# Feed-forward, context attention and top-8 routed expert layers over four batches

A Trainium2 kernel in Tile, and a series of changes to it. Each change is traced through the code, then its result is given.

The kernel runs a dense feed-forward layer over 16 row tiles of 128 tokens, then attention over a context, then a mixture of experts that sends each token to eight of them. In the attention phase a Python loop over `step` staggers `norm_q`, `scores`, `readout`, `choose` and `place_rows`, each one tile behind the one before it. `load_ctx` puts keys and values into single-slot tags of `big` and `big3` for even batches, or of `ctx2` for odd ones. `place_rows` works out list positions on the Tensor and Vector engines and writes token numbers into the DRAM tile `il_d` by eight indirect DMAs per tile; the expert phase then gathers rows by those lists. Semaphore waits come from the recorded reads and writes of each tile, and a slot passes to the next tile of its tag only when every access to the old tile is done.

## The inputs

The reference program's inputs, by name, type and shape:

~~~text
x: float32 [4, 512, 512]
ctx_2048: float32 [4, 1024, 512]
mask_BxS2_bk0: bool [4, 1024]
L0_xattn_decay: float32 []
L0_xattn_W_in: float32 [512, 512]
L0_xattn_b_in: float32 [512]
L0_xattn_W_out: float32 [512, 512]
L0_xattn_b_out: float32 [512]
L0_xattn_gamma: float32 [512]
L0_xattn_beta: float32 [512]
L0_ffn_SU_ug: float32 [512]
L0_ffn_SU_dp: float32 [2048]
L0_ffn_Wscale_ug: float32 [4096]
L0_ffn_Wscale_dp: float32 [512]
L0_ffn_W_up: float32 [2048, 512]
L0_ffn_W_gate: float32 [2048, 512]
L0_ffn_W_down: float32 [512, 2048]
L1_ffn_gate_kernel: float32 [512, 32]
L1_ffn_gate_proj: float32 [32, 512, 192]
L1_ffn_up_proj: float32 [32, 512, 192]
L1_ffn_down_proj: float32 [32, 192, 512]
~~~

## The kernel

This version passes the check below. Parts that the changes do not touch are left out, as marked.

~~~python
import math
from contextlib import ExitStack
import concourse.bass as bass
import concourse.tile as tile
from concourse import mybir
from concourse.masks import make_identity, make_upper_triangular
from concourse._compat import with_exitstack
F32 = mybir.dt.float32
I32 = mybir.dt.int32
U8 = mybir.dt.uint8
AF = mybir.ActivationFunctionType
ALU = mybir.AluOpType
AX = mybir.AxisListType
PSUM = bass.MemoryType.PSUM
DRAM = bass.MemoryType.DRAM
P = 128
EPS = 1e-5
NEG = 1e30
TOP_K = 8
EARLY = 6
ER = 2
CUT = 11
FIXED = (
# ... lines 24 to 28 left out
SPARE = 1024
LW = 16
def most_extra(tokens: int, experts: int) -> int:
    pairs, least = tokens * TOP_K, min(t * q for t, q in FIXED)
    return max(
        min(m * -(-(tokens - least) // P), (pairs - m * least + m * (P - 1)) // P)
        for m in range(1, experts + 1)
    )
@with_exitstack
def kernel_body(
# ... lines 39 to 57 left out
    w_down_t: bass.AP,
    router: bass.AP,
    w_gu: bass.AP,
    w_dn: bass.AP,
    hadamard: bass.AP,
    out: bass.AP,
):
    nc = tc.nc
    B, S, D = x.shape
    M = cn.shape[1]
    FF = w_up_t.shape[1]
    E, MI, _ = w_dn.shape
    NT = B * S
    NTT = NT // P
    TPB = S // P
    DC = D // P
    MC = M // P
    FC = FF // P
    NX = most_extra(NT, E)
    LS = NT + 272
    BL = P * SPARE // LW
    IL = -(-(E * LS + P) // BL) * BL
    XW = D + E
    xf = x.rearrange("b s d -> (b s) d")
    of = out.rearrange("b s d -> (b s) d")
    const = ctx.enter_context(tc.tile_pool(name="const", bufs=1))
    small = ctx.enter_context(tc.tile_pool(name="small", bufs=8))
    big = ctx.enter_context(tc.tile_pool(name="big", bufs=1))
    layers = ctx.enter_context(ExitStack())
    lay = layers.enter_context(tc.tile_pool(name="lay", bufs=1))
    dram = ctx.enter_context(tc.tile_pool(name="dram", bufs=1, space=DRAM))
    xn_d = dram.tile([NT + SPARE, XW], F32, name="xn_d")
    xa_d = dram.tile([CUT * P + P, XW], F32, name="xa_d")
    il_d = dram.tile([IL, LW], I32, name="il_d")
    xe_d = dram.tile([1, NX], I32, name="xe_d")
    xi_d = dram.tile([P, NX], I32, name="xi_d")
    hot_d = dram.tile([NX, E], F32, name="hot_d")
    ident = const.tile([P, P], F32, name="ident")
    make_identity(nc, ident)
    ones = const.tile([P, P], F32, name="ones")
    nc.vector.memset(ones, 1.0)
    eps_t = const.tile([P, 1], F32, name="eps_t")
    nc.vector.memset(eps_t, EPS)
    x_sb = lay.tile([P, NTT, D], F32, name="x_sb")
    def blank_rows():
        room = x_sb[:, NTT - TPB :, :].rearrange("p t d -> p (t d)")
        zeros = room[:, :XW]
        nc.gpsimd.memset(zeros, 0.0)
        fill = room[:, SPARE : 2 * SPARE].bitcast(I32)
        some = SPARE // P
        nc.gpsimd.iota(
            fill.rearrange("p (n f w) -> p n f w", f=some, w=LW),
            pattern=[[0, SPARE // LW // some], [1, some], [0, LW]],
            base=NT,
            channel_multiplier=some,
        )
        for i in range(SPARE // P):
# ... lines 115 to 121 left out
    def load_x(b):
        return nc.sync.dma_start(
            out=x_sb[:, b * TPB : (b + 1) * TPB, :],
            in_=xf[b * S : (b + 1) * S, :].rearrange("(c p) d -> p c d", p=P),
        )
    def ln_stats(src):
        st = small.tile([P, 6], F32, tag="st", name="st")
        nc.vector.bn_stats(st, src)
        mv = small.tile([P, 2], F32, tag="mv", name="mv")
        nc.vector.bn_aggr(mv, st)
        sd = small.tile([P, 1], F32, tag="sd", name="sd")
        nc.scalar.activation(sd, mv[:, 1:2], AF.Sqrt, bias=eps_t)
        rstd = small.tile([P, 1], F32, tag="rstd", name="rstd")
        nc.vector.reciprocal(rstd, sd)
        nmr = small.tile([P, 1], F32, tag="nmr", name="nmr")
# ... lines 137 to 140 left out
    def normalize(dst, src):
        _, rstd, nmr = ln_stats(src)
        nc.scalar.activation(dst, src, AF.Identity, bias=nmr, scale=rstd)
    def transpose_to(ps_pool, src, dst):
        n = src.shape[1] // P
        ps = ps_pool.tile([P, 512], F32, tag="tr", name="tr")
        for c in range(n):
            nc.tensor.transpose(
                ps[:, c * P : (c + 1) * P], src[:, c * P : (c + 1) * P], ident
            )
        nc.scalar.copy(dst, ps[:, : n * P].rearrange("p (c t) -> p c t", t=P))
    with tc.tile_pool(name="ffw", bufs=1) as ffw, tc.tile_pool(
        name="fwork", bufs=2
    ) as fwork, tc.tile_pool(name="fh", bufs=4) as fh, tc.tile_pool(
        name="ps_dn", bufs=1, space=PSUM
    ) as ps_dn:
        zero = ctx.enter_context(ExitStack())
        f0 = zero.enter_context(tc.tile_pool(name="f0", bufs=1))
        ps_gu = zero.enter_context(tc.tile_pool(name="ps_gu", bufs=3, space=PSUM))
        ps_t0 = zero.enter_context(tc.tile_pool(name="ps_t0", bufs=1, space=PSUM))
        HS, HB = S // 2, TPB // 2
        def wide(i, n, w):
            return big.tile([P, n, w], F32, tag=f"big{i}", name=f"big{i}")
# ... lines 164 to 168 left out
        kp = ffw.tile([1, 1], F32, name="kp")
        nc.scalar.dma_start(out=kp, in_=decay)
        load_x(0)
        def load_cn(dst, b, c0, n):
            nc.sync.dma_start(
                out=dst,
                in_=cn[b, c0 * P : (c0 + n) * P, :].rearrange("(c p) d -> p c d", p=P),
            )
        def load_square(dst, w):
            nc.sync.dma_start(out=dst, in_=w.rearrange("(c p) e -> p c e", p=P))
# ... lines 179 to 184 left out
        b_in_t = f0.tile([B - 1, D], F32, name="b_in_t")
        nc.sync.dma_start(out=b_in_t, in_=b_in.partition_broadcast(B - 1))
        b_out_t = f0.tile([P, D], F32, name="b_out_t")
        nc.sync.dma_start(out=b_out_t, in_=b_out.partition_broadcast(P))
        gamma_t = ffw.tile([P, D], F32, name="gamma_t")
        nc.sync.dma_start(out=gamma_t, in_=gamma.partition_broadcast(P))
        su_t = ffw.tile([P, D], F32, name="su_t")
        nc.sync.dma_start(out=su_t, in_=su_ug.partition_broadcast(P))
        sud_t = ffw.tile([P, FC], F32, name="sud_t")
        nc.sync.dma_start(out=sud_t, in_=su_dp)
        wsu_t = ffw.tile([P, 2 * FC], F32, name="wsu_t")
        nc.sync.dma_start(out=wsu_t, in_=ws_ug)
        wgu = ffw.tile([P, 2, DC, FF], F32, name="wgu")
        wgt, wup = wgu[:, 0, :, :], wgu[:, 1, :, :]
        wdn = ffw.tile([P, FC, D], F32, name="wdn")
# ... lines 200 to 211 left out
        wsd_t = ffw.tile([P, D], F32, name="wsd_t")
        nc.sync.dma_start(out=wsd_t, in_=ws_dp.partition_broadcast(P))
        def rstd_of(sd):
            rstd = small.tile([P, 1], F32, tag="rstd", name="rstd")
            nc.vector.reciprocal(rstd, sd)
            return rstd
        def stats(src):
            st = small.tile([P, 6], F32, tag="st", name="st")
            nc.vector.bn_stats(st, src)
            mv = small.tile([P, 2], F32, tag="mv", name="mv")
            nc.vector.bn_aggr(mv, st)
            sd = small.tile([P, 1], F32, tag="sd", name="sd")
            nc.scalar.activation(sd, mv[:, 1:2], AF.Sqrt, bias=eps_t)
            return mv, sd
        def scaled(dst, src, mv, sd):
            rstd = rstd_of(sd)
            nmr = small.tile([P, 1], F32, tag="nmr", name="nmr")
            nc.vector.scalar_tensor_tensor(
                out=nmr, in0=mv[:, 0:1], scalar=-1.0, in1=rstd, op0=ALU.mult, op1=ALU.mult
            )
            nc.scalar.activation(dst, src, AF.Identity, bias=nmr, scale=rstd)
        xts, xhs, summ = {}, {}, {}
        def normal_rows(b, ts, ys, got=None):
            if got is None:
                got = {i: stats(x_sb[:, b * TPB + i, :]) for i in ts}
            for i in ts:
                xt = x_sb[:, b * TPB + i, :]
                scaled(ys[i], xt, *got[i])
                nc.gpsimd.tensor_add(xt, xt, beta_t)
        def rows_of(b, ts, ys, mul=None, ps_t=None):
            xs = {i: x_sb[:, b * TPB + i, :] for i in ts}
# ... lines 243 to 259 left out
            for i in ts:
                yield "DVE", 0.4, True, 1.0
                zs[i] = fwork.tile([P, D], F32, tag="z", name="z")
                scaled(zs[i], xs[i], *got[i])
            for i in ts:
                yield "DVE", 2.4, True, 0.3
                (mul or nc.gpsimd.tensor_mul)(zs[i], zs[i], su_t)
                s = fwork.tile([P, D], F32, tag="s", name="s", bufs=1)
                r = fwork.tile([P, D], F32, tag="r", name="r", bufs=1)
# ... lines 269 to 273 left out
        def half_transform(z, s, r):
# ... lines 275 to 278 left out
            H = D // 2
            nc.vector.tensor_add(r[:, :H], s[:, :H], s[:, H:])
            nc.vector.tensor_sub(r[:, H:], s[:, :H], s[:, H:])
        def prep_had(b, cols, ps_h=None):
            if b not in xhs:
                xhs[b] = wide(b % 2, DC, S)
            for c in range(DC):
                ps = (ps_h or ps_gu).tile([P, 512], F32, tag="gu", name="gu")
# ... lines 287 to 289 left out
        def gate_up(b, fc, cols, h, between=lambda: None):
            n = cols.stop - cols.start
            fs = bass.ts(fc, P)
            g = ps_gu.tile([P, 512], F32, tag="gu", name="gu")
            u = ps_gu.tile([P, 512], F32, tag="gu", name="gu")
# ... lines 295 to 302 left out
            sg = f0.tile([P, S], F32, tag="sg", name="sg", bufs=2)
# ... lines 304 to 310 left out
        def accumulators():
            return [
                ps_dn.tile([P, 512], F32, tag=f"dn{i}", name=f"dn{i}") for i in range(TPB)
            ]
        def down(acc, h, fc):
            for i, ps in enumerate(acc):
                nc.tensor.matmul(
                    ps[:, :D], h[:, i * P : (i + 1) * P], wdn[:, fc, :],
                    start=(fc == 0), stop=(fc == FC - 1),
                )
        def finish_rows(b, acc):
            for i, ps in enumerate(acc):
                xt = x_sb[:, b * TPB + i, :]
                y = fwork.tile([P, D], F32, tag="y", name="y")
                nc.vector.tensor_mul(y, ps[:, :D], wsd_t)
                nc.gpsimd.tensor_add(xt, xt, y)
        def prep_summary(b, ps_t=None):
            ps = (ps_t or ps_t0).tile([P, 512], F32, tag="tr", name="tr")
            nc.tensor.matmul(ps[:, :D], pick[:, b - 1, :], summary, start=True, stop=True)
            summ[b] = fwork.tile([P, D], F32, tag="summ", name="summ", bufs=1)
            nc.vector.tensor_copy(summ[b], ps[:, :D])
        class spread:
            def tile(*_, tag, name, n=iter(range(TPB))):
                return ps_dn.tile([P, 512], F32, tag=f"dn{next(n)}", name="tr")
        def to_columns(ps, row, n, rhs):
            w = rhs.shape[-1]
            for c in range(DC):
                nc.tensor.matmul(
                    ps[:, c * w : (c + 1) * w], row[:n, c * P : (c + 1) * P], rhs,
                    start=True, stop=True,
                )
        def product(ps, cols, wt):
            for c in range(DC):
                nc.tensor.matmul(
                    ps, cols[:, c, :], wt[:, c, :], start=(c == 0), stop=(c == DC - 1)
                )
        def with_b_in(dst, ps, n):
            nc.vector.scalar_tensor_tensor(
                out=dst, in0=b_in_t[:n, :], scalar=wbar[:n, :], in1=ps,
                op0=ALU.mult, op1=ALU.add,
            )
        HF = FC // 2
        tws = {}
        def block(b, k, t):
            return xhs[b][:, 2 * k : 2 * k + 2, t * HS : (t + 1) * HS]
# ... lines 356 to 366 left out
        def weight(j, r, k):
            fs = bass.ts(r * HF + j, P)
            return wgu[:, :, 2 * k : 2 * k + 2, fs]
        def weight_sum(i, j):
            new = ffw.tile([P, 2, 2, P], F32, tag=f"s{i}", name=f"s{i}")
# ... lines 372 to 380 left out
        with tc.manual_schedule(engines=engines):
            nc.scalar.activation(kp, kp, AF.Sigmoid)
            beta_t = ffw.tile([P, D], F32, name="beta_t")
            nc.scalar.dma_start(out=beta_t, in_=beta.partition_broadcast(P))
            had = ffw.tile([P, P], F32, name="had")
# ... lines 386 to 389 left out
            while n < M:
# ... lines 391 to 396 left out
                if n < M:
                    k2 = small.tile([1, 1], F32, tag="k2", name="k2")
                    nc.vector.tensor_mul(k2, kp, kp)
                    kp = k2
            wps = ps_t0.tile([P, 512], F32, tag="tr", name="tr")
# ... lines 402 to 407 left out
            wcol = ffw.tile([P, MC], F32, name="wcol")
            nc.vector.tensor_copy(wcol, wps[:, :MC])
            wsum = small.tile([P, 1], F32, tag="wsum", name="wsum")
            nc.vector.reduce_sum(wsum, wcol, AX.X)
            got.update({i: stats(x_sb[:, i, :]) for i in range(2, TPB)})
            cps = ps_t0.tile([P, 512], F32, tag="tr", name="tr")
# ... lines 414 to 419 left out
            wbps = ps_gu.tile([P, 512], F32, tag="gu", name="gu")
            nc.tensor.matmul(wbps[:, 0:1], ones, wsum, start=True, stop=True)
            wbar = ffw.tile([P, 1], F32, name="wbar")
            nc.vector.tensor_copy(wbar, wbps[:, 0:1])
            row = fwork.tile([1, D], F32, tag="s", name="s", bufs=1)
            nc.vector.tensor_copy(row, cps[0:1, :D])
            cols = ps_t0.tile([P, 512], F32, tag="tr", name="tr")
            to_columns(cols, row, 1, ones[0:1, 0:1])
            csum = small.tile([P, DC, 1], F32, tag="csum", name="csum", bufs=1)
            nc.vector.tensor_copy(csum, cols[:, :DC].unsqueeze(2))
            sps = ps_gu.tile([P, 512], F32, tag="gu", name="gu")
            product(sps[0:1, :D], csum, win0)
            row = fwork.tile([1, D], F32, tag="r", name="r", bufs=1)
            with_b_in(row, sps[0:1, :D], 1)
            cols = ps_t0.tile([P, 512], F32, tag="tr", name="tr")
            to_columns(cols, row, 1, ones[0:1, :])
            stb = fwork.tile([P, DC, P], F32, tag="z", name="z")
            nc.vector.tensor_copy(stb, cols[:, : DC * P].rearrange("p (c m) -> p c m", m=P))
            sps = ps_gu.tile([P, 512], F32, tag="gu", name="gu")
            product(sps[:, :D], stb, room)
            summ[0] = fwork.tile([P, D], F32, tag="summ", name="summ", bufs=1)
            nc.vector.tensor_add(summ[0], sps[:, :D], b_out_t)
            def fold(cs):
                for c in cs:
                    ps = ps_gu.tile([P, 512], F32, tag="gu", name="gu")
                    nc.tensor.matmul(ps[:, :D], had, wdn[:, c, :], start=True, stop=True)
                    nc.scalar.copy(wdn[:, c, :], ps[:, :D])
# ... lines 447 to 457 left out
            pick = ffw.tile([B - 1, B - 1, P], F32, name="pick")
            one_of = f0.tile([P, B - 1, B - 1], F32, name="one_of")
# ... lines 460 to 465 left out
            def across():
                W = D // 4
# ... lines 468 to 479 left out
            summary = ffw.tile([B - 1, D], F32, name="summary")
            def other_summaries():
# ... lines 482 to 484 left out
                cps = ps_t0.tile([P, 512], F32, tag="tr", name="tr")
                for b in range(1, B):
                    acc = fwork.tile([P, D], F32, tag="y", name="y")
                    for c0 in range(0, MC, 2):
                        part = room[:, c0 % 4 : c0 % 4 + 2, :]
                        load_cn(part, b, c0, 2)
                        for c in range(2):
                            w = wcol[:, c0 + c : c0 + c + 1]
                            yield "DVE", 0.8, False, 0.3
                            if c0 + c == 0:
                                nc.vector.tensor_scalar_mul(acc, part[:, c, :], w)
                            else:
                                nc.vector.scalar_tensor_tensor(
                                    out=acc, in0=part[:, c, :], scalar=w, in1=acc,
# ... lines 499 to 505 left out
                row = fwork.tile([n, D], F32, tag="s", name="s", bufs=1)
                yield "DVE", 0.7, True, 0.3
                nc.vector.tensor_copy(row, cps[:n, :D])
                for wt in (load, room):
                    yield "PE", 1.0, True, 0.3
                    cols = ps_t0.tile([P, 512], F32, tag="tr", name="tr")
                    to_columns(cols, row, n, ident[:n, :n])
                    yield "DVE", 0.2, True, 0.3
                    csum = small.tile([P, DC, n], F32, tag="csum3", name="csum3", bufs=2)
# ... lines 515 to 518 left out
                    ps = ps_t0.tile([P, 512], F32, tag="tr", name="tr")
                    product(ps[:n, :D], csum, wt)
                    yield "DVE", 0.8, True, 0.3
                    if wt is load:
                        row = fwork.tile([n, D], F32, tag="r", name="r", bufs=1)
                        with_b_in(row, ps[:n, :D], n)
                    else:
                        nc.vector.tensor_add(summary, ps[:n, :D], b_out_t[:n, :])
                load_x(1)
                yield "PE", 0.9, True, 6.0
                prep_summary(1)
                y1 = [fwork.tile([P, D], F32, tag="y", name="y") for _ in range(2)] * 2
# ... lines 531 to 536 left out
            def other_half():
                yield from rows_of(0, range(HB, TPB), ys, nc.vector.tensor_mul)
                yield "PE", 1.8, True, 0.6
                prep_had(0, slice(HS, S))
                gen = other_summaries()
                works.append([gen, next(gen), 0.0])
            works = [[g, next(g), 0.0] for g in (other_half(), across())]
            pe = dve = 0.0
            UNIT = 4 * HS * 1.675e-3
            def run(units, to_evict):
# ... lines 547 to 550 left out
                while going:
                    going = False
                    for work in works:
                        gen, (engine, busy, needs, after), ready = work
                        if engine == "PE":
# ... lines 556 to 558 left out
                            work[2] = pe + after
                        else:
                            begins = max(dve, ready if needs else 0.0)
                            if begins > dve + 0.1 or begins + busy > pe + to_evict * UNIT + 1.2:
                                continue
# ... lines 564 to 569 left out
            def evicted():
                nonlocal dve
                dve = max(dve, pe + UNIT) + 0.5
# ... lines 573 to 577 left out
            def down_both(fc, after):
                down(acc[:HB], hid[:, fc, :], fc)
                run(1, 1 + after)
                down(acc[HB:], hs.pop(fc), fc)
                run(1, after)
            LATE = 4
            for fc in range(FC):
                if fc % 2 == 0:
                    h = fh.tile([P, S], F32, tag="h", name="h")
# ... lines 587 to 604 left out
        with tc.tile_pool(name="st", bufs=1) as st, tc.tile_pool(
            name="ps_q", bufs=1, space=PSUM
        ) as ps_q, tc.manual_schedule(engines=engines):
            class in_turn:
                n = 0
                def tile(*_, tag=None, name="q"):
                    i = in_turn.n % 4
                    in_turn.n += 1
                    return ps_q.tile([P, 512], F32, tag=f"q{i}", name=name)
            def products(b, j, among):
                ts = tws[b]
                def product(w, x):
                    q = in_turn.tile()
# ... lines 618 to 624 left out
                h = [fh.tile([P, S], F32, tag="h", name="h") for _ in range(2)]
                p1, u1, u2 = (
                    st.tile([P, 512], F32, tag=f"u{i}", name=f"u{i}") for i in range(3)
                )
                def gate(q, r):
                    fc = r * HF + j
                    sg = st.tile([P, HS], F32, tag="sg", name="sg", bufs=2)
                    nc.scalar.activation(
                        sg, q[:, :HS], AF.Silu, scale=wsu_t[:, FC + fc : FC + fc + 1]
                    )
                    return sg
                def up(q, r, t, sg):
                    fc = r * HF + j
                    nc.vector.scalar_tensor_tensor(
                        out=h[r][:, t * HS : (t + 1) * HS], in0=q[:, HS:],
                        scalar=wsu_t[:, fc : fc + 1], in1=sg, op0=ALU.mult, op1=ALU.mult,
                    )
# ... lines 642 to 671 left out
            def side(b):
                groups = [range(HB), range(HB, TPB)]
                got, gens = {}, {}
                def look(g):
                    got[g] = {i: stats(x_sb[:, b * TPB + i, :]) for i in groups[g]}
                def begin(g):
                    ys = [fwork.tile([P, D], F32, tag="y", name="y") for _ in range(2)] * 2
                    normal_rows(b, groups[g], ys, got[g])
                    gens[g] = rows_of(b, groups[g], ys, None, in_turn)
                    next(gens[g])
                def step(g, n=1):
                    for _ in range(n):
                        next(gens[g], None)
                def ready():
                    prep_had(b, slice(0, S), in_turn)
                    block_sums(b)
# ... lines 688 to 714 left out
            for b in range(1, B):
# ... lines 716 to 722 left out
                for j in range(HF):
                    def at(place):
                        todo.get((j, place), lambda: None)()
                    h = products(b, j, lambda: at(0))
                    at(1)
                    if j == 0:
                        if work:
                            down_of(work)
                        at(2)
                    else:
                        down_of(work, lambda: at(2))
                    work = (b, j, h)
            down_of(work)
    route_p = ctx.enter_context(tc.tile_pool(name="route", bufs=1, side="right"))
    K = TOP_K
    upper = route_p.tile([P, P], F32, name="upper")
    make_upper_triangular(nc, upper, 1.0, diag=False)
    ie_i = route_p.tile([P, E], I32, name="ie_i")
    nc.gpsimd.iota(ie_i, pattern=[[1, E]], base=0, channel_multiplier=0)
    ie = route_p.tile([P, E], F32, name="ie")
    nc.vector.tensor_copy(ie, ie_i)
    first = route_p.tile([P, E], F32, name="first")
    nc.vector.tensor_scalar(
        out=first, in0=ie, scalar1=LS / P, scalar2=1.0 / P, op0=ALU.mult, op1=ALU.add
    )
    base1 = route_p.tile([P, E], F32, name="base1")
    nc.vector.tensor_scalar(
        out=base1, in0=ie, scalar1=float(LS), scalar2=1.0, op0=ALU.mult, op1=ALU.add
    )
    nc.vector.tensor_scalar_add(base1[:, :EARLY], base1[:, :EARLY], float(ER * P))
    early1 = route_p.tile([P, E], F32, name="early1")
    nc.vector.memset(early1, 0.0)
    nc.vector.tensor_copy(early1[:, :EARLY], base1[:, :EARLY])
    most = route_p.tile([P, E], F32, name="most")
    for r, (nt, q) in enumerate(FIXED):
        nc.gpsimd.memset(most[:, r : r + 1], float(nt * q))
    xr_all = route_p.tile([P, 4, XW], F32, name="xr")
    xrs = [xr_all[:, i, :] for i in range(4)]
    slots = route_p.tile([P, NTT * K], I32, name="slots")
    cnt = route_p.tile([P, E], F32, name="cnt")
    big3 = ctx.enter_context(tc.tile_pool(name="big3", bufs=1, side="right"))
    ew = ctx.enter_context(tc.tile_pool(name="ew", bufs=3, side="right"))
    def fetch(e):
        gu = ew.tile([P, DC, 2 * MI], F32, tag="gu", name="gu")
        d1 = ew.tile([P, D], F32, tag="d1", name="d1")
        d2 = ew.tile([P, D], F32, tag="d2", name="d2")
# ... lines 769 to 774 left out
    def gather(xg, src, idx, rows):
        ins = nc.gpsimd.indirect_dma_start(
            out=xg,
            out_offset=None,
            in_=src[:, :],
            in_offset=bass.IndirectOffsetOnAxis(ap=idx, axis=0),
            bounds_check=rows - 1,
            oob_is_err=False,
        ).ins
        gathers.append(ins)
        return ins
    def read_lists(dst, src):
        ins = nc.sync.dma_start(out=dst, in_=src).ins
        for s in scatters:
            tc.add_manual_dep(
                ins, s.name,
                mybir.DependencyInfo(mybir.DependencyClass.Sync, mybir.DependencyReason.DATA),
                reason="lists written",
            )
    scatters, begun = [], []
    ps_t = ctx.enter_context(
        tc.tile_pool(name="ps_t", bufs=2, space=PSUM, reuse_waits="tile")
    )
    ps_o = ctx.enter_context(
        tc.tile_pool(name="ps_o", bufs=2, space=PSUM, reuse_waits="tile")
    )
    M2 = MI - P
    UP, LOW = slice(M2, P), slice(0, M2)
    early_p = ctx.enter_context(ExitStack())
    ee = early_p.enter_context(tc.tile_pool(name="ee", bufs=2, side="right"))
    with tc.tile_pool(name="ctx2", bufs=1) as ctx2, tc.tile_pool(
        name="aw", bufs=2
    ) as aw:
        aps_s = ctx.enter_context(ExitStack())
        ps_s = aps_s.enter_context(tc.tile_pool(name="ps_s", bufs=2, space=PSUM))
        router_t = aw.tile([P, DC, E], F32, tag="router", name="router_t", bufs=1)
        scale = 1.0 / math.sqrt(D)
        keys, values, biases, valids = {}, {}, {}, {}
        def load_ctx(b):
            def half_of(i, n, w):
                pool = ctx2 if b % 2 else big3 if i == 3 else big
                i = (2, 0, 1, 3)[i]
                return pool.tile([P, n, w], F32, tag=f"big{i}", name=f"big{i}")
            keys[b] = [half_of(i, DC, M // 2) for i in range(2)]
            values[b] = [half_of(2 + i, MC // 2, D) for i in range(2)]
            for h in range(2):
                half = bass.ts(h, M // 2)
                nc.sync.dma_start(
                    out=keys[b][h], in_=ct[b, :, half].rearrange("(c p) m -> p c m", p=P)
                )
            for h in range(2):
                half = bass.ts(h, M // 2)
                nc.sync.dma_start(
                    out=values[b][h], in_=cn[b, half, :].rearrange("(c p) d -> p c d", p=P)
                )
            mrow = aw.tile([P, M], U8, tag="mrow", name="mrow")
            nc.scalar.dma_start(out=mrow, in_=mask[b].partition_broadcast(P))
            biases[b] = aw.tile([P, M], F32, tag="mb", name="mb")
            nc.vector.tensor_scalar(
                out=biases[b], in0=mrow, scalar1=NEG, scalar2=-NEG, op0=ALU.mult, op1=ALU.add
            )
            valids[b] = aw.tile([P, 1], F32, tag="valid", name="valid")
            nc.vector.reduce_max(valids[b], mrow, AX.X)
        xns, probs, chosen = {}, {}, {}
        early, early_xg = [], {}
        run = first
        def norm_q(t):
            xns[t] = aw.tile([P, D], F32, tag="xq", name="xq")
            normalize(xns[t], x_sb[:, t, :])
        def scores(t):
            b = t // TPB
            qt = aw.tile([P, DC, P], F32, tag="qt", name="qt")
            transpose_to(ps_t, xns.pop(t), qt)
            ps = ps_s.tile([P, M], F32, tag="sc", name="sc")
            for h in range(2):
                for c in range(DC):
                    nc.tensor.matmul(
                        ps[:, bass.ts(h, M // 2)], qt[:, c, :], keys[b][h][:, c, :],
                        start=(c == 0), stop=(c == DC - 1),
                    )
            s = aw.tile([P, M], F32, tag="s", name="s", bufs=3)
            nc.vector.scalar_tensor_tensor(
                out=s, in0=ps, scalar=scale, in1=biases[b], op0=ALU.mult, op1=ALU.add
            )
            nmx = small.tile([P, 1], F32, tag="nmx", name="nmx")
            nc.vector.tensor_reduce(nmx, s, AX.X, ALU.max, negate=True)
            den = small.tile([P, 1], F32, tag="den", name="den")
            nc.scalar.activation(s, s, AF.Exp, bias=nmx, accum_out=den)
            rinv = small.tile([P, 1], F32, tag="rinv", name="rinv")
            nc.vector.reciprocal(rinv, den)
            nc.vector.tensor_mul(rinv, rinv, valids[b])
            probs[t] = (s, rinv)
        def readout(t, among=lambda: None):
            b = t // TPB
            s, rinv = probs.pop(t)
            pt = aw.tile([P, MC, P], F32, tag="pt", name="pt")
# ... lines 871 to 875 left out
            ps = ps_o.tile([P, 512], F32, tag="o", name="o")
# ... lines 877 to 890 left out
        def choose(t):
            xr = xrs[t % len(xrs)]
            rt = aw.tile([P, DC, P], F32, tag="rt", name="rt")
            transpose_to(ps_t, xr[:, :D], rt)
            yield
            ps = ps_o.tile([P, 512], F32, tag="o", name="o")
            for c in range(DC):
                nc.tensor.matmul(
                    ps[:, :E], rt[:, c, :], router_t[:, c, :], start=(c == 0), stop=(c == DC - 1)
                )
            lg = aw.tile([P, E], F32, tag="lg", name="lg")
            nc.vector.tensor_copy(lg, ps[:, :E])
            top = small.tile([P, K], F32, tag="top", name="top")
            nc.vector.max(top, lg)
            nmx = small.tile([P, 1], F32, tag="nmt", name="nmt")
            nc.vector.tensor_scalar_mul(nmx, top[:, 0:1], -1.0)
            ex = aw.tile([P, E], F32, tag="ex", name="ex")
            nc.scalar.activation(ex, lg, AF.Exp, bias=nmx)
            sel = aw.tile([P, E], F32, tag="sel", name="sel", bufs=3)
            nc.vector.match_replace(sel, top, lg, -3.0e38)
            nc.vector.tensor_single_scalar(sel, sel, -2.9e38, ALU.is_lt)
            den = small.tile([P, 1], F32, tag="dent", name="dent")
# ... lines 913 to 915 left out
            nc.vector.reciprocal(den, den)
            nc.vector.tensor_scalar_mul(xr[:, D:], ex, den)
            nc.sync.dma_start(out=xn_d[t * P : (t + 1) * P, :], in_=xr)
            if t < CUT:
                nc.sync.dma_start(out=xa_d[t * P : (t + 1) * P, :], in_=xr)
            chosen[t] = sel
        def place_rows(t):
            nonlocal run
            sel = chosen.pop(t)
            ps = ps_o.tile([P, 512], F32, tag="o", name="o")
            nc.tensor.matmul(ps[:, :E], upper, sel, start=True, stop=False)
            nc.tensor.matmul(ps[:, :E], ones, run, start=False, stop=True)
            nxt = aw.tile([P, E], F32, tag="run", name="run")
            nc.vector.tensor_add(nxt, run, sel)
            run = nxt
            val = aw.tile([P, E], F32, tag="val", name="val", bufs=1)
            nc.vector.tensor_mul(val, ps[:, :E], sel)
            slot1 = small.tile([P, K], F32, tag="slot1", name="slot1")
            nc.vector.max(slot1, val)
            nc.vector.tensor_scalar_add(slots[:, t * K : (t + 1) * K], slot1, -1.0)
            entry = aw.tile([P, LW], I32, tag="entry", name="entry", bufs=4)
            nc.gpsimd.iota(entry, pattern=[[0, LW]], base=t * P, channel_multiplier=1)
            for k in range(K):
                j = t * K + k
                ins = nc.gpsimd.indirect_dma_start(
                    out=il_d[:, :],
                    out_offset=bass.IndirectOffsetOnAxis(ap=slots[:, j : j + 1], axis=0),
                    in_=entry,
                    in_offset=None,
                    bounds_check=IL - 1,
                    oob_is_err=False,
                ).ins
                if scatters:
                    tc.declare_no_dep(ins, group="rows", reason="rows of different pairs")
                tc.add_to_no_dep_group("rows", ins)
                scatters.append(ins)
        def start_early():
            nonlocal run
            ps = ps_o.tile([P, 512], F32, tag="o", name="o")
            nc.tensor.matmul(ps[:, :E], ones, run, start=True, stop=True)
            nxt = aw.tile([P, E], F32, tag="run", name="run")
            nc.vector.tensor_tensor(nxt, ps[:, :E], early1, ALU.max)
            run = aw.tile([P, E], F32, tag="run", name="run")
            nc.vector.tensor_scalar_mul(run, nxt, 1.0 / P)
            entries = ee.tile([P, ER * P], F32, tag="h1", name="h1").bitcast(I32)
            entries = entries[:, : EARLY * ER * LW].rearrange("p (e v) -> p e v", e=EARLY)
            read_lists(
                entries,
# ... lines 964 to 967 left out
            ids = route_p.tile([P, EARLY, ER], I32, name="ids")
            nc.vector.tensor_copy(
                ids, entries.rearrange("p e (c w) -> p e c w", w=LW)[:, :, :, 0]
            )
            near = route_p.tile([P, EARLY, ER], I32, name="near")
            nc.vector.tensor_scalar_min(near, ids, float(CUT * P))
            early.extend((ids[:, e, :], near[:, e, :]) for e in range(EARLY))
        def early_rows(e):
            if e < 4:
                i = (2, 0, 1, 3)[e]
                pool = big3 if i == 3 else big
                xg = pool.tile([P, ER, XW], F32, tag=f"big{i}", name=f"big{i}")
            else:
                xg = ee.tile([P, ER, XW], F32, tag="xg", name="xg")
            for c in range(ER):
                gather(xg[:, c, :], xa_d, early[e][1][:, c : c + 1], CUT * P + P)
            early_xg[e] = xg
        load_ctx(0)
        nc.sync.dma_start(out=router_t, in_=router.rearrange("(c p) e -> p c e", p=P))
        def whole(gen):
            for _ in gen:
                pass
        for step in range(NTT):
            if step % TPB == 1 and step // TPB + 1 < B:
                load_ctx(step // TPB + 1)
            norm_q(step)
            if 1 <= step:
                scores(step - 1)
            if 2 <= step:
                whole(readout(step - 2))
            if 3 <= step:
                whole(choose(step - 3))
            if 4 <= step:
                place_rows(step - 4)
# ... lines 1002 to 1011 left out
        def dn_tile():
            dn_at.append(None)
            pool, tag = banks[len(dn_at) % len(banks)]
            return pool.tile([P, 512], F32, tag=tag, name="dn")
        def copy(i, dst, ps):
            if i % 2:
                nc.vector.tensor_copy(dst, ps)
            else:
                nc.scalar.copy(dst, ps)
        def silu_up(mul_in, h1, h2, sg, s2, nt, q):
# ... lines 1022 to 1026 left out
            for o in range(min(2, nt)):
                def odd(v):
                    return v.rearrange("p (t q) -> p t q", q=q)[:, o::2, :]
                half = LOW if o else UP
                nc.vector.tensor_mul(odd(h2[half, :n]), odd(p[M2:, :n]), odd(s2[M2:, :n]))
            return mul
        def down(h1, h2, nt, q, d1, d2):
# ... lines 1034 to 1036 left out
            for i, p in enumerate(ps):
                half = LOW if i % 2 else UP
                nc.tensor.matmul(
                    p[:q, :D], h2[half, bass.ts(i, q)], d2[half, :], start=False, stop=True
                )
            return ps
        def finish(i, ps, y, weight):
            if i % 2:
                nc.vector.tensor_scalar_mul(y, ps, weight)
            else:
                nc.scalar.activation(y, ps, AF.Copy, scale=weight)
        xgts, hs = {}, {}
        def T(e):
            xgt = xgts[e] = ee.tile([P, DC, ER * P], F32, tag="xgt", name="xgt")
            for c in range(DC):
                ps = ps_t.tile([P, 512], F32, tag="tr", name="tr")
# ... lines 1053 to 1059 left out
        def G(e, fill=iter(()), between=lambda: None):
            xgt = xgts.pop(e)
            h1, h2 = (ee.tile([P, ER * P], F32, tag=f"h{i}", name=f"h{i}") for i in (1, 2))
            sg, s2 = (
                ee.tile([P, ER * P], F32, tag=f"sg{i}", name=f"sg{i}", bufs=1) for i in (1, 2)
            )
            order = iter(range(3))
            def product():
# ... lines 1068 to 1070 left out
                p = ps_g.tile([P, 512], F32, tag="g", name="g")
# ... lines 1072 to 1082 left out
        def D_(e):
            xg = early_xg[e]
            _, d1, d2 = wts.pop(e)
            for i, p in enumerate(down(*hs.pop(e), ER, P, d1, d2)):
                finish(i, p[:, :D], xg[:, i, :D], xg[:, i, D + e : D + e + 1])
            if e + 3 < EARLY:
                wts[e + 3] = fetch(e + 3)
        last = NTT - 1
        scores(last)
        aps_s.close()
        ps_g = ctx.enter_context(
            tc.tile_pool(name="ps_g", bufs=2, space=PSUM, reuse_waits="tile")
        )
        ps_d = ctx.enter_context(
            tc.tile_pool(name="ps_d", bufs=2, space=PSUM, reuse_waits="tile")
# ... lines 1098 to 1100 left out
        with tc.manual_schedule(engines=order):
            t0, t1 = T(0), T(1)
            def parts_of(*steps):
                steps = iter(steps)
                return lambda: next(steps, lambda: None)()
            def lists_and_rows(t, e):
                place_rows(t)
                with tc.issue_after(scatters[-1]):
                    early_rows(e)
# ... lines 1110 to 1127 left out
            ps = ps_o.tile([P, 512], F32, tag="o", name="o")
# ... lines 1129 to 1131 left out
    TM = max(t for t, _ in FIXED)
    banks = [(ps_d, "d")] * 2 + [(ps_o, "o")] * 2
    with tc.tile_pool(name="rw", bufs=1, reuse_waits="tile") as rw, tc.tile_pool(
        name="er", bufs=3, reuse_waits="tile"
    ) as er, tc.tile_pool(name="ei", bufs=2, reuse_waits="tile") as ei:
        square = [P, E, E]
        def outer(v):
            return v.unsqueeze(2).to_broadcast(square)
        def inner(v):
            return v.unsqueeze(1).to_broadcast(square)
        room = xr_all[:, :3, :].rearrange("p t d -> p (t d)")
        sq = room[:, : E * E].rearrange("p (a b) -> p a b", b=E)
# ... lines 1144 to 1151 left out
        hot = rw.tile(square, F32, name="hot")
        nc.vector.tensor_tensor(hot, inner(rank), outer(ie), ALU.is_equal)
        def by_rank(name, v, dtype=F32, scale=1.0, shift=0.0):
# ... lines 1155 to 1159 left out
            i = rw.tile([P, E], dtype, name=name)
            nc.vector.tensor_scalar_add(i, f, shift)
            return i
        order_i = by_rank("order", ie, I32)
        start_i = by_rank("start", base1, I32, shift=-1.0)
        def number(tile_, r, top):
            reg = nc.sync.alloc_register(f"r{tile_.name}{r}")
            tc.keep_in_program_order(
                nc.sync.load(reg, tile_[0:1, r : r + 1], bass_reorder=False)
            )
            return nc.sync.snap(reg, donate=True, min_val=0, max_val=top)
        def turn(xg, t0, nt, q):
            xgt = ei.tile([P, DC, 512], F32, tag="xgt", name="xgt")
            for c in range(DC):
                ps = ps_t.tile([P, 512], F32, tag="tr", name="tr")
# ... lines 1175 to 1182 left out
        def gate_up(gu, xgt, nt, q):
            n = nt * q
            h1, h2 = (ei.tile([P, 512], F32, tag=t, name=t) for t in ("h1", "h2"))
            sg, s2 = (ei.tile([P, 512], F32, tag=t, name=t, bufs=1) for t in ("sg", "s2"))
            order = iter(range(3))
            def product():
                k = next(order)
                p = ps_g.tile([P, 512], F32, tag="g", name="g")
# ... lines 1191 to 1199 left out
        def add_rows(y, idx):
            ins = nc.gpsimd.indirect_dma_start(
                out=of[:, :],
                out_offset=bass.IndirectOffsetOnAxis(ap=idx, axis=0),
# ... lines 1204 to 1213 left out
            for s in adds[-2]:
                tc.add_manual_dep(
# ... lines 1216 to 1222 left out
        def weights_of(xg, one, nt, q):
            w8 = er.tile([P, TM, E], F32, tag="w8", name="w8", bufs=1)
            w = er.tile([P, TM], F32, tag="w", name="w")
            nc.vector.tensor_mul(
                w8[:q, :nt, :], xg[:q, :nt, D:], one[:q].unsqueeze(1).to_broadcast([q, nt, E])
            )
            nc.vector.reduce_sum(w[:q, :nt], w8[:q, :nt, :], AX.X)
            return w
        class Fixed:
            def __init__(self, r, nt, q):
                self.r, self.nt, self.q = r, nt, q
            def load_list(self):
                nt, q = self.nt, self.q
                at = number(start_i, self.r, (E - 1) * LS)
                ids = er.tile([P, TM, LW], I32, tag="ids", name="ids", bufs=8)
# ... lines 1238 to 1242 left out
            def load_rows(self):
                nt, q = self.nt, self.q
                self.xg = er.tile([P, TM, XW], F32, tag="xg", name="xg")
                for c in range(nt):
                    gather(self.xg[:q, c, :], xn_d, self.ids[:q, c, 0:1], NT + SPARE)
            def load_weights(self):
                self.wt = fetch(number(order_i, self.r, E - 1))
            def weights(self):
                return weights_of(self.xg, hot[:, self.r, :], self.nt, self.q)
        def output(x, t0, nt, h1, h2, w):
            q = x.q
            ps = down(h1, h2, nt, q, x.wt[1], x.wt[2])
            y = er.tile([P, 4, D], F32, tag="y", name="y")
# ... lines 1256 to 1275 left out
        def early_adds(e, after):
            with tc.issue_after(after):
                for i in range(ER):
                    add_rows(early_xg[e][:, i, :D], early[e][0][:, i : i + 1])
            adds.append([])
        LISTS = 5
# ... lines 1282 to 1307 left out
        def turned(k, t0, nt):
            xgt = turn(work[k].xg, t0, nt, work[k].q)
            if t0 + nt == work[k].nt and k + 3 < len(work):
                work[k + 3].load_rows()
            return xgt
# ... lines 1313 to 1334 left out
        n_f = rw.tile([P, E], F32, name="n_f")
        nc.vector.tensor_sub(n_f, by_rank("rows", cnt), most)
        n_i = rw.tile([P, E], I32, name="n_i")
# ... lines 1338 to 1342 left out
        nx_f = rw.tile([P, 1], F32, name="nx_f")
        nc.vector.reduce_sum(nx_f, n_f, AX.X)
        nx_i = rw.tile([1, 1], I32, name="nx_i")
        nc.vector.tensor_copy(nx_i, nx_f[0:1])
        nx = nc.values_load(nx_i[0:1, 0:1], min_val=0, max_val=NX)
        with tc.If(nx > 0):
            xe_i, xi = rw.tile([1, NX], I32, name="xe_i"), rw.tile([P, NX], I32, name="xi")
            with tc.tile_pool(name="rx", bufs=1) as rx:
                ends, step = n_f, 1
                while step < E:
                    nxt = rx.tile([P, E], F32, name=f"ends{step}")
# ... lines 1354 to 1356 left out
                ix_i = rx.tile([P, NX], I32, name="ix_i")
                nc.gpsimd.iota(ix_i, pattern=[[1, NX]], base=0, channel_multiplier=0)
                ix = rx.tile([P, NX], F32, name="ix")
                nc.vector.tensor_copy(ix, ix_i)
                pi = rx.tile([P, 1], I32, name="pi")
                nc.gpsimd.iota(pi, pattern=[[0, 1]], base=0, channel_multiplier=1)
                pf = rx.tile([P, 1], F32, name="pf")
                nc.vector.tensor_copy(pf, pi)
                order_f = rx.tile([P, E], F32, name="order_f")
                nc.vector.tensor_copy(order_f, order_i)
                first_r = rx.tile([P, E], F32, name="first_r")
                nc.vector.tensor_copy(first_r, start_i)
                nc.vector.tensor_add(first_r, first_r, most)
                ex = rx.tile([P, NX], F32, name="ex")
                at = rx.tile([P, NX], F32, name="at")
                row = rx.tile([P, NX], F32, name="row")
                for n0 in range(0, NX, 64):
                    ns = slice(n0, min(n0 + 64, NX))
                    shape = [P, ns.stop - n0, E]
                    def by_tile(v):
                        return v[:, ns].unsqueeze(2).to_broadcast(shape)
                    def by_expert(v):
                        return v.unsqueeze(1).to_broadcast(shape)
                    tab = big.tile(shape, F32, tag="big0", name="big0")
                    one = big.tile(shape, F32, tag="big1", name="big1")
# ... lines 1382 to 1402 left out
            with tc.For_i(0, nx, 1) as i:
                one = bass.ds(i, 1)
                e_t = er.tile([1, 1], I32, tag="e_t", name="e_t", bufs=1)
                nc.sync.dma_start(out=e_t, in_=xe_d[:, one])
                row = er.tile([P, 1], I32, tag="row", name="row", bufs=1)
                nc.sync.dma_start(out=row, in_=xi_d[:, one])
                hot_t = er.tile([P, E], F32, tag="hot", name="hot", bufs=1)
# ... lines 1410 to 1412 left out
                entry = er.tile([P, LW], I32, tag="ids1", name="ids1", bufs=1)
                gather(entry, il_d, row, IL)
                ids = entry.unsqueeze(1)
                e = nc.sync.value_load(e_t[0:1, 0:1], min_val=0, max_val=E - 1)
                x = Fixed(0, 1, P)
                x.wt, x.ids = fetch(e), ids
                x.xg = er.tile([P, TM, XW], F32, tag="xg", name="xg")
                gather(x.xg[:, 0, :], xn_d, entry[:, 0:1], NT + SPARE)
                hs = gate_up(x.wt[0], turn(x.xg, 0, 1, P), 1, P)
                output(x, 0, 1, *hs[:2], weights_of(x.xg, hot_t, 1, P))
                adds.append([])
_OUTS = [((4, 512, 512), "float32")]
def _laid_out(inputs):
    import numpy as np
    a = {k: np.asarray(v) for k, v in inputs.items()}
    def cols(v):
        return v.reshape(-1, P).T
# ... lines 1430 to 1436 left out
    laid = {
# ... lines 1438 to 1454 left out
        "w_down_t": a["L0_ffn_W_down"].T,
        "router": a["L1_ffn_gate_kernel"],
        "w_gu": gu,
        "w_dn": a["L1_ffn_down_proj"],
# ... lines 1459 to 1461 left out
def kernel(**inputs):
# ... lines 1463 to 1467 left out
    for name, a in _laid_out(inputs).items():
        arrays[f"in_{name}_dram"] = a
        args.append(
            nc.dram_tensor(
# ... lines 1472 to 1474 left out
    for i, (shape, dtype) in enumerate(_OUTS):
        dt = mybir.dt.from_np(_np.dtype(dtype))
        args.append(nc.dram_tensor(f"out_{i}_dram", shape, dt, kind="ExternalOutput").ap())
# ... lines 1478 to 1483 left out
~~~

## The check

Each version is built for the chip and then run in the instruction-level simulator with its race detector on. The run must end, and the outputs must be finite and agree with the reference within bounds. A version can fail by a data race (a PSUM bank conflict among them), a semaphore race, a deadlock, NaN or inf, wrong values, a read of memory that it has not written, or a refusal by the build. The simulator fills memory that was never written with NaN and refuses most reads of bytes that still belong to an earlier tile. Tile gives a tile its slot at its first write; tiles of one tag take their slots in the order in which the code first writes them, while other ready work may be reordered; a deadlock over slots is found when the kernel is built.

## Change 1, to the kernel above

~~~diff
--- before.py
+++ after.py
@@ -745,6 +745,8 @@
     nc.vector.tensor_scalar(
         out=first, in0=ie, scalar1=LS / P, scalar2=1.0 / P, op0=ALU.mult, op1=ALU.add
     )
+    tok = route_p.tile([P, NTT], I32, name="tok")
+    nc.gpsimd.iota(tok, pattern=[[P, NTT]], base=0, channel_multiplier=1)
     base1 = route_p.tile([P, E], F32, name="base1")
     nc.vector.tensor_scalar(
         out=base1, in0=ie, scalar1=float(LS), scalar2=1.0, op0=ALU.mult, op1=ALU.add
@@ -808,6 +810,7 @@
         aps_s = ctx.enter_context(ExitStack())
         ps_s = aps_s.enter_context(tc.tile_pool(name="ps_s", bufs=2, space=PSUM))
         router_t = aw.tile([P, DC, E], F32, tag="router", name="router_t", bufs=1)
+        nc.sync.dma_start(out=router_t, in_=router.rearrange("(c p) e -> p c e", p=P))
         scale = 1.0 / math.sqrt(D)
         keys, values, biases, valids = {}, {}, {}, {}
         def load_ctx(b):
@@ -928,13 +931,13 @@
             nxt = aw.tile([P, E], F32, tag="run", name="run")
             nc.vector.tensor_add(nxt, run, sel)
             run = nxt
-            val = aw.tile([P, E], F32, tag="val", name="val", bufs=1)
+            val = aw.tile([P, E], F32, tag="val", name="val")
             nc.vector.tensor_mul(val, ps[:, :E], sel)
             slot1 = small.tile([P, K], F32, tag="slot1", name="slot1")
             nc.vector.max(slot1, val)
             nc.vector.tensor_scalar_add(slots[:, t * K : (t + 1) * K], slot1, -1.0)
-            entry = aw.tile([P, LW], I32, tag="entry", name="entry", bufs=4)
-            nc.gpsimd.iota(entry, pattern=[[0, LW]], base=t * P, channel_multiplier=1)
+            entry = aw.tile([P, LW], I32, tag="entry", name="entry")
+            nc.vector.tensor_copy(entry, tok[:, t : t + 1].to_broadcast([P, LW]))
             for k in range(K):
                 j = t * K + k
                 ins = nc.gpsimd.indirect_dma_start(
@@ -983,7 +986,6 @@
                 gather(xg[:, c, :], xa_d, early[e][1][:, c : c + 1], CUT * P + P)
             early_xg[e] = xg
         load_ctx(0)
-        nc.sync.dma_start(out=router_t, in_=router.rearrange("(c p) e -> p c e", p=P))
         def whole(gen):
             for _ in gen:
                 pass
~~~

The change fills `entry` by a vector copy from a new index table `tok` instead of a gpsimd iota, gives `entry` and `val` two slots each, and loads `router_t` before `load_ctx(0)`. Two things are to be checked: whether each `entry` slot is rewritten only after the indirect DMAs reading it finish, and whether `tok[:, t : t + 1]` holds the values the iota wrote.

Each `place_rows(t)` writes one `entry` tile with the vector copy and reads it in eight indirect DMAs, one per `k`. Pool `aw` has `bufs=2`, so call t takes the slot of call t-2. That slot is released by all accessors of the old tile, so the copy waits for eight scatter completions. Only scatters enter `tc.add_to_no_dep_group("rows", ins)`, so this wait stands. Those scatters read only `slots` columns and the `entry` of their own call, which Vector wrote earlier, and wait for nothing that comes after the copy, so the wait ends.

`tok` is written once. `pattern=[[P, NTT]]` with `channel_multiplier=1` puts 128t + p in column t of partition p; NTT is 2048/128 = 16 and t stops at 15. No other tile has that name, `route_p` stays open, and each copy depends on the iota as its writer. The Trainium skill, "VectorE: DVE Perf Modes", states that integers pass through fp32 exactly below 2^24; the largest here is 2047.

The `router_t` load also precedes its first reader, `choose(0)` at step 3.

Verdict: it passes the check.

Result: the version passed the check.

## Change 2, on top of change 1

~~~diff
--- before.py
+++ after.py
@@ -745,8 +745,6 @@
     nc.vector.tensor_scalar(
         out=first, in0=ie, scalar1=LS / P, scalar2=1.0 / P, op0=ALU.mult, op1=ALU.add
     )
-    tok = route_p.tile([P, NTT], I32, name="tok")
-    nc.gpsimd.iota(tok, pattern=[[P, NTT]], base=0, channel_multiplier=1)
     base1 = route_p.tile([P, E], F32, name="base1")
     nc.vector.tensor_scalar(
         out=base1, in0=ie, scalar1=float(LS), scalar2=1.0, op0=ALU.mult, op1=ALU.add
@@ -810,7 +808,6 @@
         aps_s = ctx.enter_context(ExitStack())
         ps_s = aps_s.enter_context(tc.tile_pool(name="ps_s", bufs=2, space=PSUM))
         router_t = aw.tile([P, DC, E], F32, tag="router", name="router_t", bufs=1)
-        nc.sync.dma_start(out=router_t, in_=router.rearrange("(c p) e -> p c e", p=P))
         scale = 1.0 / math.sqrt(D)
         keys, values, biases, valids = {}, {}, {}, {}
         def load_ctx(b):
@@ -937,7 +934,7 @@
             nc.vector.max(slot1, val)
             nc.vector.tensor_scalar_add(slots[:, t * K : (t + 1) * K], slot1, -1.0)
             entry = aw.tile([P, LW], I32, tag="entry", name="entry")
-            nc.vector.tensor_copy(entry, tok[:, t : t + 1].to_broadcast([P, LW]))
+            nc.gpsimd.iota(entry, pattern=[[0, LW]], base=t * P, channel_multiplier=1)
             for k in range(K):
                 j = t * K + k
                 ins = nc.gpsimd.indirect_dma_start(
@@ -986,6 +983,7 @@
                 gather(xg[:, c, :], xa_d, early[e][1][:, c : c + 1], CUT * P + P)
             early_xg[e] = xg
         load_ctx(0)
+        nc.sync.dma_start(out=router_t, in_=router.rearrange("(c p) e -> p c e", p=P))
         def whole(gen):
             for _ in gen:
                 pass
~~~

The change removes `tok`, fills `entry` by the gpsimd iota again, and puts the `router_t` load back after `load_ctx(0)`, leaving `entry` and `val` with the pool's two slots. Two things are to be checked: whether `router_t` is loaded before `choose` first reads it, and whether the iota rewrites an `entry` slot only after the eight scatters reading it have finished.

The load `out=router_t` stands after `load_ctx(0)` and ahead of `for step in range(NTT)`. Its readers are the matmuls on `router_t[:, c, :]` in `choose`, first called as `choose(0)` when step is 3. The DMA fills all DC = 4 chunks of the `[P, DC, E]` tile, so no byte of it stays unwritten. The matmuls follow the DMA as readers of what it wrote and wait for its completion.

In `place_rows` the iota writes `entry` and TOP_K = 8 scatters read it. With two slots, call t reuses the slot of call t-2. Iota and scatters are issued from gpsimd, but a scatter that has been issued may still be reading; the Trainium skill, "DMA: Bandwidth & Descriptors", counts a DMA as landed only at its full 16 increments. The slot's release depends on all eight scatters of call t-2, so the iota waits for their completions. Their inputs, `slots` and that call's `entry`, were written earlier in the code, so the wait ends.

The replaced copy was the only reader of `tok`, so nothing reads the removed table.

Verdict: it passes the check.

Result: the version passed the check.

## Change 3, on top of change 1

~~~diff
--- before.py
+++ after.py
@@ -931,7 +931,7 @@
             nxt = aw.tile([P, E], F32, tag="run", name="run")
             nc.vector.tensor_add(nxt, run, sel)
             run = nxt
-            val = aw.tile([P, E], F32, tag="val", name="val")
+            val = aw.tile([P, E], F32, tag="val", name="val", bufs=1)
             nc.vector.tensor_mul(val, ps[:, :E], sel)
             slot1 = small.tile([P, K], F32, tag="slot1", name="slot1")
             nc.vector.max(slot1, val)
~~~

The change gives `val` one slot instead of two, while `entry` keeps two slots and its copy from `tok`. Two things are to be checked: whether `tensor_mul` writes `val` only after the previous call's `nc.vector.max` has read it, and whether the vector copy into `entry` can always obtain a slot once the scatters of an earlier `place_rows` complete.

In each `place_rows` call, `nc.vector.tensor_mul(val, ps[:, :E], sel)` writes `val` and `nc.vector.max(slot1, val)` is its only reader. The next call's `val` is a new tile of the same tag with one slot. Its first write needs that slot, and the release depends on both accesses to the old tile, the `max` included. The `max` of one call stands before the `tensor_mul` of the next, on the same engine, and the lines after it read `slot1`. One live `val` at a time is therefore enough, and the wait always ends.

The copy into `entry` in call t waits for the eight scatters of call t-2, because two slots hold calls t-2 and t-1. While it waits, Vector's in-order queue holds everything behind it. Those scatters need eight columns of `slots` and the `entry` of call t-2; Vector wrote both ahead of the waiting copy. `tok` needs only its one iota, before the loop. No instruction behind the stalled copy is needed for the scatters to complete, so the slot comes free.

Verdict: it passes the check.

Result: the version passed the check.

## Change 4, on top of change 2

~~~diff
--- before.py
+++ after.py
@@ -808,6 +808,7 @@
         aps_s = ctx.enter_context(ExitStack())
         ps_s = aps_s.enter_context(tc.tile_pool(name="ps_s", bufs=2, space=PSUM))
         router_t = aw.tile([P, DC, E], F32, tag="router", name="router_t", bufs=1)
+        first_q = big.tile([P, 4, D], F32, tag="big0", name="big0")
         scale = 1.0 / math.sqrt(D)
         keys, values, biases, valids = {}, {}, {}, {}
         def load_ctx(b):
@@ -839,7 +840,7 @@
         early, early_xg = [], {}
         run = first
         def norm_q(t):
-            xns[t] = aw.tile([P, D], F32, tag="xq", name="xq")
+            xns[t] = first_q[:, t, :] if t < 2 else aw.tile([P, D], F32, tag="xq", name="xq")
             normalize(xns[t], x_sb[:, t, :])
         def scores(t):
             b = t // TPB
~~~

The change allocates `first_q` under tag `big0` of `big` and makes `norm_q` write tiles 0 and 1 into it instead of into `xq` tiles. Two things are to be checked: whether `first_q` and `keys[0][1]` obtain the `big0` slot in an order that lets `scores` run, and whether `first_q[:, t, :]` keeps its rows until `transpose_to` has read them.

`load_ctx(0)` maps the indices through `(2, 0, 1, 3)`, so `keys[0][1]` is a `big0` tile of `big`, which has `bufs=1`. Its DMA, `out=keys[b][h]` with h = 1, stands before `for step in range(NTT)`. `first_q` is allocated earlier, but its first write is `nc.scalar.activation(dst, src, ...)` in `normalize`, reached through `norm_q(0)` at step 0. A slot goes by first write, so `keys[0][1]` takes the only one and `first_q` waits for its release.

That release needs the matmuls of `scores(0)` to `scores(3)` on `keys[b][h][:, c, :]`. `scores(0)` first runs `transpose_to(ps_t, xns.pop(t), qt)`, and `xns[0]` is `first_q[:, 0, :]`. The slot waits for the matmuls, the matmuls for `qt`, `qt` for the transposes, the transposes for the activation, and the activation for the slot. `scores(1)` is caught in the same way through `first_q[:, 1, :]`.

The second place would hold: the transposes are accessors of `first_q`, so its bytes could not pass on before they read. It is never written, and the build meets a closed circle.

Verdict: it deadlocks.

Result: the version deadlocked.

~~~text
DeadlockException: Deadlock detected!
Tile big2_4174 (needed by I-4178, InstDMACopy from kernel.py::823) is waiting for a slot of tag 'big2' (without tag= or offset=, a tile's tag is its name) of pool 'big' (bufs=1); all of that tag's slots are held by big2_3788.
Tile big0_3787 (needed by I-3813, InstActivation from kernel.py::143) is waiting for a slot of tag 'big0' (without tag= or offset=, a tile's tag is its name) of pool 'big' (bufs=1); all of that tag's slots are held by big0_3789.
Tile big1_4176 (needed by I-4180, InstDMACopy from kernel.py::828) is waiting for a slot of tag 'big1' (without tag= or offset=, a tile's tag is its name) of pool 'big' (bufs=1); all of that tag's slots are held by big1_3790.
[cut]
~~~

## Change 5, on top of change 2

~~~diff
--- before.py
+++ after.py
@@ -808,6 +808,7 @@
         aps_s = ctx.enter_context(ExitStack())
         ps_s = aps_s.enter_context(tc.tile_pool(name="ps_s", bufs=2, space=PSUM))
         router_t = aw.tile([P, DC, E], F32, tag="router", name="router_t", bufs=1)
+        first_q = big.tile([P, 4, D], F32, tag="big0", name="big0")
         scale = 1.0 / math.sqrt(D)
         keys, values, biases, valids = {}, {}, {}, {}
         def load_ctx(b):
@@ -839,7 +840,7 @@
         early, early_xg = [], {}
         run = first
         def norm_q(t):
-            xns[t] = aw.tile([P, D], F32, tag="xq", name="xq")
+            xns[t] = first_q[:, t, :] if t < 1 else aw.tile([P, D], F32, tag="xq", name="xq")
             normalize(xns[t], x_sb[:, t, :])
         def scores(t):
             b = t // TPB
~~~

The change allocates `first_q` under tag `big0` of `big` and makes `norm_q` write tile 0 into it, while later tiles still use `xq`. Two things are to be checked: whether `transpose_to` reads `first_q[:, 0, :]` before its bytes pass to another tile, and whether `first_q` and `keys[0][1]` obtain the `big0` slot in an order that lets `scores(0)` run.

`first_q[:, 0, :]` is written by the activation in `normalize` and read by the four transposes of `transpose_to` in `scores(0)`. Those transposes are accessors of the tile, so its slot could pass on only after them. The rows would be kept once written.

The slot decides. `keys[0][1]` is `half_of(1, ...)`, which gives tag `big0` in `big`, with one slot. Its DMA stands in `load_ctx(0)`, ahead of the step loop; the first write of `first_q` comes in `norm_q(0)`, at step 0. Slots are given in the order of first writes, so `keys[0][1]` holds the slot and `first_q` waits for it.

`keys[0][1]` is released only after the matmuls of all four calls `scores(0)` to `scores(3)`. The last three take their rows from `xq`, but `scores(0)` needs `qt` from the transposes of `first_q[:, 0, :]`. Its matmuls wait for the transposes, the transposes for the activation, the activation for the slot, and the slot for those matmuls. One slot and two tiles close the circle, which the build finds.

Verdict: it deadlocks.

Result: the version deadlocked.

~~~text
DeadlockException: Deadlock detected!
Tile big2_4175 (needed by I-4179, InstDMACopy from kernel.py::823) is waiting for a slot of tag 'big2' (without tag= or offset=, a tile's tag is its name) of pool 'big' (bufs=1); all of that tag's slots are held by big2_3788.
Tile big0_3787 (needed by I-3813, InstActivation from kernel.py::143) is waiting for a slot of tag 'big0' (without tag= or offset=, a tile's tag is its name) of pool 'big' (bufs=1); all of that tag's slots are held by big0_3789.
Tile big1_4177 (needed by I-4181, InstDMACopy from kernel.py::828) is waiting for a slot of tag 'big1' (without tag= or offset=, a tile's tag is its name) of pool 'big' (bufs=1); all of that tag's slots are held by big1_3790.
[cut]
~~~
